# A change to a kernel

A Trainium2 kernel in Tile for eight cores. Each change is traced through the code before it is run; then its result is given, and at the end why.

## The inputs

From the reference program:

~~~python
kernel_name = 'mk_decoder_postln_d1_seqx_r8_0b9aef'
~~~

The reference program's inputs, by name, type and shape, before any split over the cores:

~~~text
x: bfloat16 [16, 256, 128]
ctx_1024: bfloat16 [16, 1601, 128]
L0_attn_Wr: bfloat16 [128, 128]
L0_attn_Wk: bfloat16 [128, 128]
L0_attn_Wv: bfloat16 [128, 128]
L0_attn_Wo: bfloat16 [128, 128]
L0_attn_decay: bfloat16 [128]
L0_attn_ln_w: bfloat16 [128]
L0_xattn_Wq: bfloat16 [128, 1024]
L0_xattn_bq: bfloat16 [1024]
L0_xattn_Wk: bfloat16 [128, 1024]
L0_xattn_bk: bfloat16 [1024]
L0_xattn_Wv: bfloat16 [128, 1024]
L0_xattn_bv: bfloat16 [1024]
L0_xattn_Wo: bfloat16 [1024, 128]
L0_xattn_bo: bfloat16 [128]
L0_ffn_Wr: bfloat16 [128, 8]
L0_ffn_W1: bfloat16 [8, 128, 512]
L0_ffn_W2: bfloat16 [8, 512, 128]
~~~

## The kernel

This version passes the check below.

~~~python
import ml_dtypes
import numpy as np
from concourse import mybir
import concourse.bass as bass
AF = mybir.ActivationFunctionType
OP = mybir.AluOpType
AX = mybir.AxisListType
BF = mybir.dt.bfloat16
F32 = mybir.dt.float32
U32 = mybir.dt.uint32
I32 = mybir.dt.int32
PSUM = bass.MemoryType.PSUM
P = 128
NU = 4
NCH = 13
H = 16
E = 8
LK = 1601
GROUPS = [list(range(8))]
DEN_MIN = 1e-25
DEN_MAX = 1e25
def input_shard_spec():
    return {}
def kernel(tc, ins, outs):
    nc = tc.nc
    out = outs[0]
    ident_np = np.eye(P, dtype=np.float32)
    bf_np = np.concatenate([ident_np, np.triu(np.ones((P, P), np.float32), 1)], axis=1).astype(ml_dtypes.bfloat16)
    consts_np = np.concatenate([ident_np, np.tile(np.arange(E, dtype=np.float32)[None], (P, 1))], axis=1)
    lower_np = np.repeat((np.arange(8)[None, :] < np.arange(8)[:, None]).astype(np.float32), E, axis=1)
    bf_d = nc.inline_tensor(bf_np, name="bf_tab")
    consts_d = nc.inline_tensor(consts_np, name="consts_tab")
    lower_d = nc.inline_tensor(lower_np, name="lower_tab")
    from contextlib import ExitStack
    with ExitStack() as es:
        sb = es.enter_context(tc.tile_pool(name="sb", bufs=1))
        wk = es.enter_context(tc.tile_pool(name="wk", bufs=2))
        ep = es.enter_context(tc.tile_pool(name="ep", bufs=19))
        hp = es.enter_context(tc.tile_pool(name="hp", bufs=4))
        psS = es.enter_context(tc.tile_pool(name="psS", bufs=2, space=PSUM))
        psO = es.enter_context(tc.tile_pool(name="psO", bufs=1, space=PSUM))
        psM = es.enter_context(tc.tile_pool(name="psM", bufs=3, space=PSUM))
        pid = nc.sync.partition_id()
        cvec = sb.tile([P, 2], BF, name="cvec")
        nc.sync.dma_start(out=cvec[:, 0:1], in_=ins["L0_attn_decay"][:].rearrange("(p o) -> p o", o=1))
        wa = sb.tile([P, 4, P], BF, name="wa")
        bfc = sb.tile([P, 2 * P], BF, name="bfc")
        nc.scalar.dma_start(out=wa[:, 0, :], in_=ins["L0_attn_Wk"][:, :])
        nc.scalar.dma_start(out=wa[:, 1, :], in_=ins["L0_attn_Wv"][:, :])
        nc.scalar.dma_start(out=wa[:, 2, :], in_=ins["L0_attn_Wr"][:, :])
        nc.scalar.dma_start(out=bfc[:], in_=bf_d[:, :])
        pid = nc.sync.partition_id()
        xs = sb.tile([P, NU, P], BF, name="xs")
        def load_x(b):
            nc.sync.dma_start(
                out=xs[:, 2 * b:2 * b + 2, :],
                in_=ins["x"][bass.ds(pid + 8 * b, 1), :, :].rearrange("o (u p) d -> p (o u) d", p=P),
            )
        cn = []
        for b in range(2):
            t = sb.tile([P, NCH, P], BF, name=f"cn{b}")
            nc.gpsimd.memset(t[64:128, 12, :], 0.0)
            cn.append(t)
        def load_ctx(b):
            nc.sync.dma_start(
                out=cn[b][:, 0:12, :],
                in_=ins["ctx_1024"][bass.ds(pid + 8 * b, 1), 0:1536, :].rearrange("o (p j) d -> p (o j) d", j=12),
            )
            nc.sync.dma_start(
                out=cn[b][0:65, 12, :],
                in_=ins["ctx_1024"][bass.ds(pid + 8 * b, 1), 1536:1601, :].rearrange("o p d -> p (o d)"),
            )
        wq = sb.tile([P, 1024], BF, name="wq")
        wkk = sb.tile([P, 1024], BF, name="wkk")
        wv = sb.tile([P, 1024], BF, name="wv")
        wo = sb.tile([P, 8, P], BF, name="wo")
        bqv = sb.tile([P, 16], BF, name="bqv")
        bo = sb.tile([1, P], BF, name="bo")
        wr = sb.tile([P, E], BF, name="wr")
        consts = sb.tile([P, P + E], F32, name="consts")
        lower = sb.tile([P, 64], F32, name="lower")
        w1 = sb.tile([P, E, 512], BF, name="w1")
        w2 = sb.tile([P, E, 4, P], BF, name="w2")
        load_x(0)
        nc.sync.dma_start(out=wa[:, 3, :], in_=ins["L0_attn_Wo"][:, :])
        nc.sync.dma_start(out=wq[:], in_=ins["L0_xattn_Wq"][:, :])
        nc.sync.dma_start(out=wkk[:], in_=ins["L0_xattn_Wk"][:, :])
        nc.sync.dma_start(out=cvec[:, 1:2], in_=ins["L0_attn_ln_w"][:].rearrange("(p o) -> p o", o=1))
        load_ctx(0)
        with nc.allow_non_contiguous_dma(reason="bias columns"):
            nc.sync.dma_start(out=bqv[:, 0:8], in_=ins["L0_xattn_bq"][:].rearrange("(c p) -> p c", p=P))
        nc.sync.dma_start(out=wv[:], in_=ins["L0_xattn_Wv"][:, :])
        load_x(1)
        load_ctx(1)
        nc.sync.dma_start(out=wo[:], in_=ins["L0_xattn_Wo"][:, :].rearrange("(c p) d -> p c d", p=P))
        with nc.allow_non_contiguous_dma(reason="bias columns"):
            nc.sync.dma_start(out=bqv[:, 8:16], in_=ins["L0_xattn_bv"][:].rearrange("(c p) -> p c", p=P))
        nc.sync.dma_start(out=bo[:], in_=ins["L0_xattn_bo"][:].rearrange("(o p) -> o p", o=1))
        nc.sync.dma_start(out=wr[:], in_=ins["L0_ffn_Wr"][:, :])
        nc.sync.dma_start(out=consts[:], in_=consts_d[:, :])
        nc.sync.dma_start(out=lower[:], in_=lower_d[bass.ds(pid, 1), :].to_broadcast([P, 64]))
        nc.sync.dma_start(out=w1[:], in_=ins["L0_ffn_W1"][:, :, :].rearrange("e d f -> d e f"))
        nc.sync.dma_start(out=w2[:], in_=ins["L0_ffn_W2"][:, :, :].rearrange("e (p c) d -> p e c d", c=4))
        identb = bfc[:, 0:P]
        ub = bfc[:, P:2 * P]
        identf = consts[:, 0:P]
        iota8 = consts[:, P:P + E]
        warm = sb.tile([P, 1], F32, name="warm")
        nc.vector.memset(warm[:], 0.0)
        nc.scalar.activation(warm[:], warm[:], AF.Tanh)
        onesb = sb.tile([P, P], BF, name="onesb")
        nc.vector.memset(onesb[:], 1.0)
        wkB = sb.tile([P, 8, 2, P], BF, name="wkB")
        nc.vector.memset(wkB[0:64, :, 1, :], 0.0)
        nc.vector.memset(wkB[64:128, :, 0, :], 0.0)
        onesf = sb.tile([P, P], F32, name="onesf")
        nc.gpsimd.memset(onesf[:], 1.0)
        meanb = sb.tile([P, 1], BF, name="meanb")
        nc.gpsimd.memset(meanb[:], 1.0 / 128)
        mhalf = sb.tile([P, 4], F32, name="mhalf")
        nc.gpsimd.memset(mhalf[:], -0.5)
        zf = sb.tile([P, 256], F32, name="zf")
        nc.gpsimd.memset(zf[:], 0.0)
        xT = sb.tile([P, NU * P], BF, name="xT")
        def x_turn(b):
            pt = psM.tile([P, 1024], BF, tag="m", name="pt")
            for k in range(2):
                nc.tensor.transpose(pt[:, k * P:(k + 1) * P], xs[:, 2 * b + k, :], identb)
            nc.vector.tensor_copy(xT[:, b * 256:b * 256 + 256], pt[:, 0:256])
        asum = sb.tile([P, 4], F32, name="asum")
        s4 = sb.tile([P, 4], F32, name="s4")
        hs = sb.tile([P, 8], F32, name="hs")
        wq3 = sb.tile([P, 4, P], BF, name="wq3")
        waT = sb.tile([P, 4, P], BF, name="waT")
        def tern_scale(i0, i1):
            nc.vector.tensor_reduce(out=asum[:, i0:i1], in_=wa[:, i0:i1, :], axis=AX.X, op=OP.add, apply_absolute_value=True)
            nc.vector.tensor_scalar(s4[:, i0:i1], asum[:, i0:i1], 1.0 / 128, 1e-5, OP.mult, OP.max)
            nc.vector.tensor_scalar(hs[:, i0:i1], s4[:, i0:i1], 0.5, None, OP.mult)
            nc.vector.tensor_scalar(hs[:, 4 + i0:4 + i1], s4[:, i0:i1], -0.5, None, OP.mult)
        def tern(i):
            neg = wk.tile([P, P], BF, tag="neg", name="neg")
            nc.vector.tensor_scalar(neg[:], wa[:, i, :], hs[:, 4 + i:5 + i], None, OP.is_lt)
            nc.vector.scalar_tensor_tensor(wq3[:, i, :], wa[:, i, :], hs[:, i:i + 1], neg[:], OP.is_gt, OP.subtract)
        def tern_turn(i0, i1):
            pt = psM.tile([P, 1024], BF, tag="m", name="pt")
            for i in range(i0, i1):
                nc.tensor.transpose(pt[:, i * P:(i + 1) * P], wq3[:, i, :], identb)
            return pt
        def tern_put(pt, i0, i1):
            nc.vector.tensor_copy(waT[:, i0:i1, :].rearrange("p a b -> p (a b)"), pt[:, i0 * P:i1 * P])
        dec = sb.tile([P, 1], F32, name="dec")
        decc = sb.tile([P, 1], F32, name="decc")
        dth = sb.tile([P, 1], F32, name="dth")
        gs = sb.tile([P, 256], F32, name="gs")
        nc.vector.memset(gs[:, 0:1], 1e10)
        skv = sb.tile([P, 1], F32, name="skv")
        lnwf = sb.tile([P, 1], F32, name="lnwf")
        sobc = sb.tile([P, P], F32, name="sobc")
        def decay0():
            nc.scalar.activation(dth[:], cvec[:, 0:1], AF.Tanh, scale=0.5)
            nc.vector.tensor_scalar(dec[:], dth[:], 0.5, 0.5, OP.mult, OP.add)
            nc.vector.tensor_scalar(decc[:], dec[:], 1e-7, None, OP.max)
            nc.vector.tensor_tensor_scan(gs[:, 1:P], decc[:].to_broadcast([P, P - 1]), zf[:, 1:P], 1e10, OP.mult, OP.add)
        def decay1():
            nc.vector.tensor_tensor_scan(gs[:, P:256], decc[:].to_broadcast([P, P]), zf[:, 0:P], gs[:, P - 1:P], OP.mult, OP.add)
        zhi = [sb.tile([P, P], BF, name=f"zhi{u}") for u in range(NU)]
        zsq = [sb.tile([P, P], BF, name=f"zsq{u}") for u in range(NU)]
        sts = {}
        def rwkv_mm(u):
            s = slice(u * P, (u + 1) * P)
            pkv = psM.tile([P, 512], F32, tag="m", name="pkv")
            for i in range(3):
                nc.tensor.matmul(pkv[:, i * P:(i + 1) * P], lhsT=waT[:, i, :], rhs=xT[:, s], start=(i == 0), stop=(i == 2))
            return pkv
        def rwkv_ew(u, pkv, mid=None):
            gsl = gs[:, (u % 2) * P:(u % 2 + 1) * P]
            kg = wk.tile([P, P], F32, tag="kg", name="kg")
            nc.vector.scalar_tensor_tensor(kg[:], gsl, 1.0, pkv[:, 0:P], OP.min, OP.mult)
            kv = wk.tile([P, P], F32, tag="kv", name="kv")
            nc.vector.scalar_tensor_tensor(kv[:], pkv[:, P:2 * P], skv[:], kg[:], OP.mult, OP.mult)
            rth = wk.tile([P, P], F32, tag="rth", name="rth")
            nc.scalar.activation(rth[:], pkv[:, 2 * P:3 * P], AF.Tanh, scale=hs[:, 2:3])
            rl = wk.tile([P, P], F32, tag="rl", name="rl")
            nc.scalar.activation(rl[:], rth[:], AF.Identity, scale=lnwf[:], bias=lnwf[:])
            if mid:
                mid()
            st = wk.tile([P, P], F32, tag="st", name="st")
            ini = 0.0 if u % 2 == 0 else sts[u - 1][:, P - 1:P]
            nc.vector.tensor_tensor_scan(st[:], decc[:].to_broadcast([P, P]), kv[:], ini, OP.mult, OP.add)
            sts[u] = st
            zz = wk.tile([P, P], BF, tag="zz", name="zz")
            nc.vector.scalar_tensor_tensor(zz[:], rth[:], 1.0, st[:], OP.add, OP.mult)
            nc.vector.tensor_tensor(zsq[u][:], zz[:], zz[:], OP.mult)
            nc.vector.tensor_tensor(zhi[u][:], rl[:], st[:], OP.mult)
        def rwkv(u):
            rwkv_ew(u, rwkv_mm(u))
        def layernorm(dst, src, tag, mid=None):
            st6 = wk.tile([P, 6], F32, tag="st6", name="st6")
            nc.vector.bn_stats(st6[:], src)
            mv = wk.tile([P, 2], F32, tag="mv", name="mv")
            nc.vector.bn_aggr(mv[:], st6[:])
            rstd = wk.tile([P, 1], F32, tag="rstd", name="rstd")
            ve = wk.tile([P, 1], F32, tag="ve", name="ve")
            nc.vector.tensor_scalar(ve[:], mv[:, 1:2], 1e-5, None, OP.add)
            nc.gpsimd.tensor_tensor(rstd[:], ve[:], mhalf[:, 0:1], OP.pow)
            if mid:
                mid()
            for d in dst:
                nc.vector.tensor_scalar(d, src, mv[:, 0:1], rstd[:], OP.subtract, OP.mult)
        x1 = [sb.tile([P, P], F32, name=f"x1_{u}") for u in range(NU)]
        x1y = [sb.tile([P, P], F32, name=f"x1y_{u}") for u in range(NU)]
        x1T = [sb.tile([P, P], BF, name=f"x1T_{u}") for u in range(NU)]
        x1bs = {}
        def attn_out(u, mid1=None, mid2=None):
            pa = psM.tile([P, 512], F32, tag="m", name="pa")
            nc.tensor.matmul(pa[:, P:P + 1], lhsT=zsq[u][:], rhs=meanb[:], start=True, stop=False)
            nc.tensor.matmul(pa[:, 0:P], lhsT=zhi[u][:], rhs=waT[:, 3, :], start=False, stop=True)
            ms = wk.tile([P, 1], F32, tag="ms", name="ms")
            nc.vector.tensor_scalar(ms[:], pa[:, P:P + 1], 1e-6, None, OP.add)
            rr = wk.tile([P, 1], F32, tag="rr", name="rr")
            nc.gpsimd.tensor_tensor(rr[:], ms[:], mhalf[:, 0:1], OP.pow)
            if mid1:
                mid1()
            t1 = wk.tile([P, P], F32, tag="t1", name="t1")
            nc.vector.scalar_tensor_tensor(t1[:], pa[:, 0:P], rr[:], sobc[:], OP.mult, OP.mult)
            t2 = wk.tile([P, P], F32, tag="t2", name="t2")
            nc.vector.tensor_tensor(t2[:], t1[:], xs[:, u, :], OP.add)
            x1b = wk.tile([P, P], BF, tag="x1b", name="x1b")
            layernorm([x1b[:], x1[u][:]], t2[:], "a", mid2)
            x1bs[u] = x1b
        def attn_turn(u):
            p2 = psM.tile([P, 1024], BF, tag="m", name="p2")
            nc.tensor.transpose(p2[:, 0:P], x1bs[u][:], identb)
            nc.vector.tensor_copy(x1T[u][:], p2[:, 0:P])
        wqT = sb.tile([P, 8, P], BF, name="wqT")
        def wq_turn():
            pt = psS.tile([P, 2048], BF, tag="sc", name="pt")
            for c in range(8):
                nc.tensor.transpose(pt[:, c * P:(c + 1) * P], wq[:, c * P:(c + 1) * P], identb)
            nc.scalar.copy(wqT[:].rearrange("p a b -> p (a b)"), pt[:, 0:1024])
        def wk_turn():
            pt = psS.tile([P, 2048], BF, tag="sc", name="pt")
            for c in range(8):
                nc.tensor.transpose(pt[:, c * P:(c + 1) * P], wkk[:, c * P:(c + 1) * P], identb)
            return pt
        def wk_put(pt, k):
            r = slice(64 * k, 64 * k + 64)
            nc.scalar.copy(wkB[r, :, k, :], pt[r, 0:1024].rearrange("p (a b) -> p a b", a=8))
        aw = sb.tile([P, H, P], BF, name="aw")
        def make_A(c):
            pa4 = psS.tile([P, 1024], F32, tag="sc", name="pa4")
            for k in range(4):
                nc.tensor.matmul(
                    pa4[:, k * 256:(k + 1) * 256], lhsT=wqT[:, c + k, :],
                    rhs=wkB[:, c + k, :, :].rearrange("p a b -> p (a b)"), start=(k % 2 == 0), stop=(k % 2 == 1),
                )
            nc.scalar.copy(aw[:, 2 * c:2 * c + 8, :].rearrange("p a b -> p (a b)"), pa4[:])
        qbias = sb.tile([P, H], F32, name="qbias")
        def make_qbias():
            pb = psM.tile([P, 512], F32, tag="m", name="pb")
            for h in range(H):
                nc.tensor.matmul(pb[:, h:h + 1], lhsT=wkB[:, h // 2, h % 2, :], rhs=bqv[:, h // 2:h // 2 + 1], start=(h == 0), stop=(h == H - 1))
            nc.vector.tensor_copy(qbias[:], pb[:, 0:H])
        cT = [sb.tile([P, NCH * P], BF, name=f"cT{b}") for b in range(2)]
        V = [[sb.tile([P, H, 65], BF, name=f"V{b}_{j}") for j in range(NCH)] for b in range(2)]
        for b in range(2):
            for j in range(NCH):
                if j < 12:
                    nc.gpsimd.memset(V[b][j][:, :, 64], 1.0)
                else:
                    nc.gpsimd.memset(V[b][j][:, :, 64], 0.0)
                    nc.gpsimd.memset(V[b][j][0:65, :, 64], 1.0)
        def ctx_T(b, part, eng):
            j0, j1 = ((0, 7), (7, 13))[part]
            p3 = psM.tile([P, 1024], BF, tag="m", name="p3")
            for j in range(j0, j1):
                nc.tensor.transpose(p3[:, (j - j0) * P:(j - j0 + 1) * P], cn[b][:, j, :], identb)
            if eng == "act":
                nc.scalar.copy(cT[b][:, j0 * P:j1 * P], p3[:, 0:(j1 - j0) * P])
            else:
                nc.vector.tensor_copy(cT[b][:, j0 * P:j1 * P], p3[:, 0:(j1 - j0) * P])
        def v_half(b, j, hh, eng, pool=None, tag="m"):
            pv2 = (pool or psM).tile([P, 512], F32, tag=tag, name="pv2")
            nc.tensor.matmul(pv2[:], lhsT=cT[b][:, j * P:(j + 1) * P], rhs=wv[:, hh * 512:(hh + 1) * 512], start=True, stop=True)
            src = pv2[:].rearrange("p (h d) -> p h d", d=64)
            dst = V[b][j][:, hh * 8:(hh + 1) * 8, 0:64]
            if eng == "act":
                nc.scalar.copy(dst, src)
            else:
                nc.vector.tensor_copy(dst, src)
        ybias = sb.tile([P, P], F32, name="ybias")
        yrow = sb.tile([1, P], F32, name="yrow")
        def make_yrow():
            pby = psM.tile([P, 512], F32, tag="m", name="pby")
            for c in range(8):
                nc.tensor.matmul(pby[0:1, 0:P], lhsT=bqv[:, 8 + c:9 + c], rhs=wo[:, c, :], start=(c == 0), stop=False)
            nc.tensor.matmul(pby[0:1, 0:P], lhsT=onesb[0:1, 0:1], rhs=bo[:], start=False, stop=True)
            nc.vector.tensor_copy(yrow[:], pby[0:1, 0:P])
        def make_ybias():
            pby = psM.tile([P, 512], F32, tag="m", name="pby")
            nc.tensor.matmul(pby[:, 0:P], lhsT=onesf[0:1, :], rhs=yrow[:], start=True, stop=True)
            nc.vector.tensor_copy(ybias[:], pby[:, 0:P])
        def x1_bias(u):
            nc.gpsimd.tensor_tensor(x1y[u][:], x1[u][:], ybias[:], OP.add)
        den = sb.tile([P, NU, H], F32, name="den")
        x2 = [sb.tile([P, P], F32, name=f"x2_{u}") for u in range(NU)]
        oh = [sb.tile([P, E], F32, name=f"oh_{u}") for u in range(NU)]
        ohb = [sb.tile([P, E], BF, name=f"ohb_{u}") for u in range(NU)]
        ptok = [sb.tile([P, 1], F32, name=f"ptok_{u}") for u in range(NU)]
        rnk = [sb.tile([P, E], F32, name=f"rnk_{u}") for u in range(NU)]
        acc = [sb.tile([P, P], F32, name=f"acc_{u}") for u in range(NU)]
        wrf = sb.tile([P, E], F32, name="wrf")
        obs = {}
        def finish_group(u, g, po):
            osb = wk.tile([P, 260], F32, tag="osb", name="osb")
            nc.vector.tensor_copy(osb[:], po[:, 0:260])
            o4 = osb[:].rearrange("p (h d) -> p h d", d=65)
            rd = wk.tile([P, 4], F32, tag="rd", name="rd")
            nc.vector.reciprocal(rd[:], o4[:, :, 64])
            ob = wk.tile([P, 4, 64], BF, tag="ob", name="ob")
            nc.vector.tensor_tensor(ob[:], o4[:, :, 0:64], rd[:].unsqueeze(2).to_broadcast([P, 4, 64]), OP.mult)
            nc.gpsimd.tensor_copy(den[:, u, 4 * g:4 * g + 4], o4[:, :, 64])
            obs[u, g] = ob
        def turn_group(u, g):
            ob = obs.pop((u, g))
            p4 = psM.tile([P, 1024], BF, tag="m", name="p4")
            for k in range(2):
                nc.tensor.transpose(p4[:, k * P:(k + 1) * P], ob[:, 2 * k:2 * k + 2, :].rearrange("p a b -> p (a b)"), identb)
            nc.vector.tensor_copy(OTs[u][:, 2 * g:2 * g + 2, :].rearrange("p a b -> p (a b)"), p4[:, 0:2 * P])
        qTs, OTs, xTbs = {}, {}, {}
        def qgroup(u, g):
            if g == 0:
                qTs[u] = wk.tile([P, H, P], BF, tag="qT", name="qT")
            pq = psM.tile([P, 512], F32, tag="m", name="pq")
            for k in range(4):
                nc.tensor.matmul(pq[:, k * P:(k + 1) * P], lhsT=aw[:, 4 * g + k, :], rhs=x1T[u][:], start=(k == 0), stop=(k == 3))
            nc.vector.tensor_tensor(
                qTs[u][:, 4 * g:4 * g + 4, :], pq[:].rearrange("p (a b) -> p a b", a=4),
                qbias[:, 4 * g:4 * g + 4].unsqueeze(2).to_broadcast([P, 4, P]), OP.add,
            )
        pos = {}
        def scores(u, i, between):
            b = u // 2
            S = psS.tile([P, 1024], F32, tag="sc", name="S")
            bus = (2 * i, 2 * i + 1)
            for k, bu in enumerate(bus):
                g, j = divmod(bu, NCH)
                nc.tensor.matmul(
                    S[:, k * 512:(k + 1) * 512], lhsT=cT[b][:, j * P:(j + 1) * P],
                    rhs=qTs[u][:, 4 * g:4 * g + 4, :].rearrange("p a b -> p (a b)"), start=True, stop=True,
                )
                if k == 0:
                    between()
            Et = ep.tile([P, 1024], BF, tag="E", name="Et")
            nc.scalar.activation(Et[:], S[:], AF.Exp, scale=0.125)
            return [(u, Et, k, bu) for k, bu in enumerate(bus)]
        def av(item):
            u, Et, k, bu = item
            b = u // 2
            g, j = divmod(bu, NCH)
            if j == 0:
                pos[g] = psO.tile([P, 512], F32, tag="o", name="po")
                if g == 0:
                    OTs[u] = wk.tile([P, 8, P], BF, tag="OT", name="OT")
            po = pos[g]
            for h in range(4):
                nc.tensor.matmul(
                    po[:, h * 65:(h + 1) * 65], lhsT=Et[:, k * 512 + h * P:k * 512 + (h + 1) * P],
                    rhs=V[b][j][:, 4 * g + h, :], start=(j == 0 and h == 0), stop=(j == NCH - 1 and h == 3),
                )
            if j == NCH - 1:
                finish_group(u, g, po)
        def post(u):
            py = psM.tile([P, 512], F32, tag="m", name="py")
            for c in range(8):
                nc.tensor.matmul(py[:, 0:P], lhsT=OTs[u][:, c, :], rhs=wo[:, c, :], start=(c == 0), stop=(c == 7))
            t2 = wk.tile([P, P], F32, tag="t2", name="t2")
            nc.vector.tensor_tensor(t2[:], py[:, 0:P], x1y[u][:], OP.add)
            layernorm([x2[u][:]], t2[:], "x")
        xTfs = {}
        def x2_turn(u):
            p5 = psM.tile([P, 512], F32, tag="m", name="p5")
            nc.tensor.transpose(p5[:, 0:P], x2[u][:], identf)
            xTf = wk.tile([P, P], F32, tag="xTf", name="xTf")
            nc.vector.tensor_copy(xTf[:], p5[:, 0:P])
            xTb = wk.tile([P, P], BF, tag="xTb", name="xTb")
            nc.vector.tensor_copy(xTb[:], xTf[:])
            xTbs[u], xTfs[u] = xTb, xTf
        def route(u):
            xTf = xTfs[u]
            p6 = psM.tile([P, 512], F32, tag="m", name="p6")
            nc.tensor.matmul(p6[:, 0:E], lhsT=xTf[:], rhs=wrf[:], start=True, stop=True)
            lg = wk.tile([P, E], F32, tag="lg", name="lg")
            nc.vector.tensor_copy(lg[:], p6[:, 0:E])
            m8 = wk.tile([P, E], F32, tag="m8", name="m8")
            nc.vector.max(m8[:], lg[:])
            i8 = wk.tile([P, E], U32, tag="i8", name="i8")
            nc.vector.max_index(i8[:], m8[:], lg[:])
            fi = wk.tile([P, 1], F32, tag="fi", name="fi")
            nc.vector.tensor_copy(fi[:], i8[:, 0:1])
            nc.vector.tensor_scalar(oh[u][:], iota8, fi[:], None, OP.is_equal)
            nc.vector.tensor_copy(ohb[u][:], oh[u][:])
            nm = wk.tile([P, 1], F32, tag="nm", name="nm")
            nc.vector.tensor_scalar(nm[:], m8[:, 0:1], -1.0, None, OP.mult)
            ex = wk.tile([P, E], F32, tag="ex", name="ex")
            se = wk.tile([P, 1], F32, tag="se", name="se")
            nc.scalar.activation(ex[:], lg[:], AF.Exp, bias=nm[:], accum_out=se[:])
            nc.vector.reciprocal(ptok[u][:], se[:])
        def rank(u):
            p7 = psM.tile([P, 512], F32, tag="m", name="p7")
            first = u % 2 == 0
            nc.tensor.matmul(p7[:, 0:E], lhsT=ub, rhs=ohb[u][:], start=True, stop=first)
            if not first:
                nc.tensor.matmul(p7[:, 0:E], lhsT=onesb[:], rhs=ohb[u - 1][:], start=False, stop=True)
            nc.vector.tensor_copy(rnk[u][:], p7[:, 0:E])
        def ffn_mm2(u, e, hb, pool, tag):
            pz = pool.tile([P, 512], F32, tag=tag, name="pz")
            for c in range(4):
                nc.tensor.matmul(pz[:, 0:P], lhsT=hb[:, c * P:(c + 1) * P], rhs=w2[:, e, c, :], start=(c == 0), stop=(c == 3))
            if e == 0:
                nc.vector.tensor_scalar(acc[u][:], pz[:, 0:P], oh[u][:, 0:1], None, OP.mult)
            else:
                nc.vector.scalar_tensor_tensor(acc[u][:], pz[:, 0:P], oh[u][:, e:e + 1], acc[u][:], OP.mult, OP.add)
        def ffn_mm1(u, e, dst):
            w1e = w1[:, e, :].rearrange("p (f c) -> p c f", c=4)
            for c in range(4):
                nc.tensor.matmul(dst[:, c * P:(c + 1) * P], lhsT=w1e[:, c, :], rhs=xTbs[u][:], start=(c == 0), stop=(c == 3))
        hbs_ = {}
        def ffn1(u, e, eng="dve"):
            ph = psM.tile([P, 512], F32, tag="m", name="ph")
            ffn_mm1(u, e, ph[:])
            hb = wk.tile([P, 512], BF, tag="hb", name="hb")
            if eng == "act":
                nc.scalar.activation(hb[:], ph[:], AF.Relu)
            else:
                nc.vector.tensor_scalar(hb[:], ph[:], 0.0, None, OP.max)
            hbs_[u, e] = hb
        def ffn2(u, e):
            ffn_mm2(u, e, hbs_.pop((u, e)), psM, "m")
        def ffn_tail(u):
            hbs = []
            for e2 in range(4):
                ph = psS.tile([P, 1024], F32, tag="sc", name="ph")
                for k in range(2):
                    ffn_mm1(u, 2 * e2 + k, ph[:, k * 512:(k + 1) * 512])
                for k in range(2):
                    hb = hp.tile([P, 512], BF, tag="hbt", name="hbt")
                    if k == 0:
                        nc.scalar.activation(hb[:], ph[:, 0:512], AF.Relu)
                    else:
                        nc.vector.tensor_scalar(hb[:], ph[:, 512:1024], 0.0, None, OP.max)
                    hbs.append(hb)
                if e2 > 0:
                    for k in range(2):
                        e = 2 * e2 - 2 + k
                        ffn_mm2(u, e, hbs[e], psM, "m")
            for e in (6, 7):
                ffn_mm2(u, e, hbs[e], psM, "m")
        low3 = lower[:].rearrange("p (r e) -> p r e", e=E)
        allc = [sb.tile([P, 8, E + 1], F32, name=f"allc{b}") for b in range(2)]
        tot0 = sb.tile([P, E], F32, name="tot0")
        def counts(b):
            cnt = wk.tile([P, E + 1], F32, tag="cnt", name="cnt")
            p8 = psM.tile([P, 512], F32, tag="m", name="p8")
            nc.tensor.matmul(p8[:, E:E + 1], lhsT=onesb[:], rhs=bads[b][:], start=True, stop=False)
            for k in range(2):
                nc.tensor.matmul(p8[:, 0:E], lhsT=onesb[:], rhs=ohb[2 * b + k][:], start=False, stop=(k == 1))
            nc.vector.tensor_copy(cnt[:], p8[:, 0:E + 1])
            return cnt
        bads = [sb.tile([P, 1], BF, name=f"bads{b}") for b in range(2)]
        def check_range(b):
            d2 = den[:, 2 * b:2 * b + 2, :].rearrange("p a b -> p (a b)")
            okh = wk.tile([P, 2 * H], F32, tag="okh", name="okh")
            nc.vector.tensor_scalar(okh[:], d2, DEN_MAX, None, OP.is_le)
            okb = wk.tile([P, 2 * H], F32, tag="okb", name="okb")
            oks = wk.tile([P, 1], F32, tag="oks", name="oks")
            nc.vector.scalar_tensor_tensor(okb[:], d2, DEN_MIN, okh[:], OP.is_ge, OP.mult, accum_out=oks[:])
            nc.vector.tensor_scalar(bads[b][:], oks[:], -1.0, 2.0 * H, OP.mult, OP.add)
        def send_counts(b, cnt):
            with tc.collective(replica_groups=GROUPS, shared_outs=[allc[b][:]], sems=1) as cc:
                (rs,) = cc.sems
                cc.remote_dma_broadcast_einops(allc[b][:], cnt[:], remote_sem=rs, repeat="R p f -> S p R f")
                cc.wait_inc(rs, 16, acquire=[allc[b][:]])
        mine = [sb.tile([P, 2, P], BF, name=f"mine{b}") for b in range(2)]
        every = [sb.tile([P, 8, 256], BF, name=f"every{b}") for b in range(2)]
        pre = [sb.tile([P, E], F32, name=f"pre{b}") for b in range(2)]
        def prefix(b):
            ml = wk.tile([P, 8, E], F32, tag="ml", name="ml")
            nc.vector.tensor_tensor(ml[:], allc[b][:, :, 0:E], low3, OP.mult)
            nc.vector.tensor_reduce(out=pre[b][:], in_=ml[:].rearrange("p r e -> p e r"), axis=AX.X, op=OP.add)
            if b == 0:
                nc.vector.tensor_reduce(out=tot0[:], in_=allc[0][:, :, 0:E].rearrange("p r e -> p e r"), axis=AX.X, op=OP.add)
            else:
                nc.vector.tensor_tensor(pre[1][:], pre[1][:], tot0[:], OP.add)
        kps = {}
        def keep(u):
            rk = wk.tile([P, E], F32, tag="rk", name="rk")
            nc.vector.tensor_tensor(rk[:], rnk[u][:], pre[u // 2][:], OP.add)
            rt = wk.tile([P, 1], F32, tag="rt", name="rt")
            rj = wk.tile([P, E], F32, tag="rj", name="rj")
            nc.vector.scalar_tensor_tensor(rj[:], rk[:], 1.0, oh[u][:], OP.mult, OP.mult, accum_out=rt[:])
            kps[u] = wk.tile([P, 1], F32, tag=f"kp{u}", name=f"kp{u}")
            nc.vector.tensor_scalar(kps[u][:], rt[:], 512.0, ptok[u][:], OP.is_lt, OP.mult)
        def final(u):
            b, k = divmod(u, 2)
            t2 = wk.tile([P, P], F32, tag="t2", name="t2")
            nc.vector.scalar_tensor_tensor(t2[:], acc[u][:], kps[u][:], x2[u][:], OP.mult, OP.add)
            layernorm([mine[b][:, k, :]], t2[:], "f")
        def gather(b):
            with tc.collective(replica_groups=GROUPS, shared_outs=[every[b][:]], sems=1) as cc:
                (rs2,) = cc.sems
                cc.remote_dma_broadcast_einops(every[b][:], mine[b][:].rearrange("p u d -> p (u d)"), remote_sem=rs2, repeat="R p f -> S p R f")
                cc.wait_inc(rs2, 16, acquire=[every[b][:]])
            for r4 in range(2):
                nc.sync.dma_start(
                    out=out[8 * b + 4 * r4:8 * b + 4 * r4 + 4, :, :].rearrange("r (t p) d -> p (r t) d", p=P),
                    in_=every[b][:, 4 * r4:4 * r4 + 4, :].rearrange("p r (t d) -> p (r t) d", t=2),
                )
        ENG = mybir.EngineType
        def spin(n, w=512):
            pw = psO.tile([P, 512], F32, tag="o", name="pw")
            for _ in range(n):
                nc.tensor.matmul(pw[:, 0:w], lhsT=wkB[:, 0, 0, :], rhs=wkB[:, 0:4, :, :].rearrange("p a b c -> p (a b c)")[:, 0:w], start=True, stop=True)
        with tc.manual_schedule(engines={ENG.PE, ENG.Activation, ENG.DVE}):
            tern_scale(0, 3)
            x_turn(0)
            for i in range(3):
                tern(i)
            wq_turn()
            pt = tern_turn(0, 3)
            nc.vector.scalar_tensor_tensor(skv[:], s4[:, 0:1], 0.5, s4[:, 1:2], OP.mult, OP.mult)
            tern_scale(3, 4)
            tern_put(pt, 0, 3)
            ptk = wk_turn()
            decay0()
            nc.vector.tensor_copy(lnwf[:], cvec[:, 1:2])
            pkv = rwkv_mm(0)
            dg = sb.tile([P, P], F32, name="dg")
            nc.gpsimd.tensor_scalar(dg[:], identb, s4[:, 3:4], None, OP.mult)
            rwkv_ew(0, pkv, lambda: tern(3))
            pt = tern_turn(3, 4)
            wk_put(ptk, 0)
            wk_put(ptk, 1)
            pso = psM.tile([P, 512], F32, tag="m", name="pso")
            nc.tensor.matmul(pso[:, 0:P], lhsT=onesf[:], rhs=dg[:], start=True, stop=True)
            tern_put(pt, 3, 4)
            nc.vector.tensor_copy(sobc[:], pso[:, 0:P])
            attn_out(0, lambda: ctx_T(0, 0, "dve"), lambda: ctx_T(0, 1, "dve"))
            make_A(0)
            attn_turn(0)
            make_qbias()
            qgroup(0, 0)
            make_A(4)
        fills = {}
        def at(step, fn):
            fills.setdefault(step, []).append(fn)
        V0_END = 16
        for k in range(2 * NCH):
            at(k * V0_END // (2 * NCH), lambda k=k: v_half(0, k // 2, k % 2, "act" if k % 3 == 0 else "dve", *((psO, "o") if k % 4 == 3 else (psM, "m"))))
        for g in range(1, 4):
            at(5 * g - 2, lambda g=g: qgroup(0, g))
        at(4, lambda: decay1())
        at(4, lambda: rwkv(1))
        at(9, lambda: attn_out(1))
        at(14, lambda: attn_turn(1))
        for g in range(4):
            at((20, 23, 29, 36)[g], lambda g=g: qgroup(1, g))
        at(22, lambda: ctx_T(1, 0, "dve"))
        at(24, lambda: ctx_T(1, 1, "dve"))
        for k in range(2 * NCH):
            at(30 + k * 24 // (2 * NCH), lambda k=k: v_half(1, k // 2, k % 2, "dve" if k % 3 == 0 else "act"))
        at(19, lambda: nc.vector.tensor_copy(wrf[:], wr[:]))
        at(25, make_yrow)
        at(27, make_ybias)
        for u in range(2):
            at(28, lambda u=u: x1_bias(u))
        at(24, lambda: x_turn(1))
        at(27, lambda: rwkv(2))
        at(30, lambda: rwkv(3))
        at(33, lambda: attn_out(2))
        at(38, lambda: attn_turn(2))
        at(36, lambda: attn_out(3))
        at(41, lambda: attn_turn(3))
        for u in range(2, 4):
            at(44, lambda u=u: x1_bias(u))
        for u in (2, 3):
            for g in range(4):
                at(26 * u - 8 + 6 * g, lambda u=u, g=g: qgroup(u, g))
        def after_unit(u, t):
            at(t + 5, lambda: post(u))
            at(t + 9, lambda: x2_turn(u))
            at(t + 11, lambda: route(u))
            at(t + 14, lambda: rank(u))
            every_ = 2 if u < 2 else 1
            for e in range(E):
                at(t + 12 + every_ * e, lambda e=e: ffn1(u, e, "act" if u == 0 or e % 4 == 3 else "dve"))
                at(t + 13 + every_ * e, lambda e=e: ffn2(u, e))
            if u == 1:
                at(t + 16, lambda: check_range(0))
                at(t + 17, lambda: cn0.update(c=counts(0)))
                at(t + 17, lambda: send_counts(0, cn0["c"]))
                at(t + 30, lambda: (prefix(0), keep(0), keep(1)))
                at(t + 32, lambda: (final(0), final(1)))
                at(t + 35, lambda: gather(0))
        cn0 = {}
        pend = []
        todo = []
        def fill_one():
            if todo:
                todo.pop(0)()
        def av_one(step):
            u, Et, k, bu = pend[0]
            av(pend.pop(0))
            g, j = divmod(bu, NCH)
            if j == NCH - 1:
                at(step + 2, lambda: turn_group(u, g))
                if g == 3 and u < 3:
                    after_unit(u, step)
        with tc.manual_schedule(engines={ENG.PE, ENG.Activation}):
            for step in range(26 * NU):
                todo += fills.pop(step, [])
                pend += scores(step // 26, step % 26, fill_one)
                if step < V0_END:
                    n = 0
                else:
                    n = min(4, max(0, len(pend) - 4))
                if n == 0:
                    fill_one()
                for _ in range(n):
                    av_one(step)
                    fill_one()
                while len(todo) > 1:
                    fill_one()
            step = 26 * NU
            while pend:
                av_one(step)
                todo += fills.pop(step, [])
                fill_one()
                step += 1
            while fills or todo:
                todo += fills.pop(step, [])
                while todo:
                    fill_one()
                step += 1
        post(3)
        x2_turn(3)
        route(3)
        rank(3)
        check_range(1)
        send_counts(1, counts(1))
        ffn_tail(3)
        prefix(1)
        keep(2)
        keep(3)
        final(2)
        final(3)
        gather(1)
        flg = sb.tile([P, 2], F32, name="flg")
        for b in range(2):
            nc.vector.tensor_reduce(out=flg[:, b:b + 1], in_=allc[b][:, :, E], axis=AX.X, op=OP.add)
        flgi = sb.tile([P, 1], I32, name="flgi")
        nc.vector.tensor_tensor(flgi[:], flg[:, 0:1], flg[:, 1:2], OP.add)
        def attention_max(u):
            b = u // 2
            for g in range(4):
                qgroup(u, g)
            Ob = sb.tile([P, H, 64], BF, tag="Obm", name="Ob")
            with tc.For_i(0, H, 1) as h:
                qh = wk.tile([P, P], BF, tag="qh", name="qh")
                nc.vector.tensor_copy(qh[:], qTs[u][:, bass.ds(h, 1), :].rearrange("p a b -> p (a b)"))
                m2 = wk.tile([P, 2], F32, tag="m2m", name="m2")
                Ss = []
                for k in range(2):
                    S = psS.tile([P, 1024], F32, tag="sc", name="S")
                    w = 1024 if k == 0 else LK - 1024
                    for c in range(0, w, 512):
                        n = min(512, w - c)
                        nc.tensor.matmul(S[:, c:c + n], lhsT=qh[:], rhs=cT[b][:, k * 1024 + c:k * 1024 + c + n], start=True, stop=True)
                    nc.vector.tensor_reduce(out=m2[:, k:k + 1], in_=S[:, 0:w], axis=AX.X, op=OP.max)
                    Ss.append((S, w))
                nm = wk.tile([P, 1], F32, tag="nmm", name="nm")
                nc.vector.tensor_tensor(nm[:], m2[:, 0:1], m2[:, 1:2], OP.max)
                nc.vector.tensor_scalar(nm[:], nm[:], -0.125, None, OP.mult)
                Em = cn[0][:].rearrange("p a b -> p (a b)")
                nc.vector.memset(Em[:, LK:NCH * P], 0.0)
                for k, (S, w) in enumerate(Ss):
                    nc.scalar.activation(Em[:, k * 1024:k * 1024 + w], S[:, 0:w], AF.Exp, bias=nm[:], scale=0.125)
                ET = cn[1][:].rearrange("p a b -> p (a b)")
                for j0, j1 in ((0, 7), (7, 13)):
                    p3 = psM.tile([P, 1024], BF, tag="m", name="p3")
                    for j in range(j0, j1):
                        nc.tensor.transpose(p3[:, (j - j0) * P:(j - j0 + 1) * P], Em[:, j * P:(j + 1) * P], identb)
                    nc.vector.tensor_copy(ET[:, j0 * P:j1 * P], p3[:, 0:(j1 - j0) * P])
                po = psO.tile([P, 512], F32, tag="o", name="po")
                for j in range(NCH):
                    vh = wk.tile([P, 65], BF, tag="vhm", name="vh")
                    nc.vector.tensor_copy(vh[:], V[b][j][:, bass.ds(h, 1), :].rearrange("p a b -> p (a b)"))
                    nc.tensor.matmul(po[:, 0:65], lhsT=ET[:, j * P:(j + 1) * P], rhs=vh[:], start=(j == 0), stop=(j == NCH - 1))
                rd = wk.tile([P, 1], F32, tag="rdm", name="rd")
                nc.vector.reciprocal(rd[:], po[:, 64:65])
                nc.vector.tensor_scalar(Ob[:, bass.ds(h, 1), :].rearrange("p a b -> p (a b)"), po[:, 0:64], rd[:], None, OP.mult)
            OTs[u] = wk.tile([P, 8, P], BF, tag="OT", name="OT")
            p4 = psM.tile([P, 1024], BF, tag="m", name="p4")
            for k in range(8):
                nc.tensor.transpose(p4[:, k * P:(k + 1) * P], Ob[:, 2 * k:2 * k + 2, :].rearrange("p a b -> p (a b)"), identb)
            nc.vector.tensor_copy(OTs[u][:].rearrange("p a b -> p (a b)"), p4[:])
        outside = nc.values_load(flgi[0:1, 0:1], min_val=0, max_val=1 << 20)
        with tc.If(outside > 0):
            for u in range(NU):
                attention_max(u)
                post(u)
                x2_turn(u)
                route(u)
                rank(u)
                ffn_tail(u)
            for b in range(2):
                send_counts(b, counts(b))
                prefix(b)
                for k in range(2):
                    keep(2 * b + k)
                    final(2 * b + k)
                gather(b)
~~~

## The check

Each version is built for the chip and then run in the instruction-level simulator with its race detector on. The run must end, and the outputs must be finite and agree with the reference within bounds. A version can fail by a data race, a semaphore race, a deadlock, NaN or inf, wrong values, a read of memory that it has not written, or a refusal by the build. The simulator fills memory that was never written with NaN and refuses most reads of bytes that still belong to an earlier tile. Tile gives a tile its slot at its first write; tiles of one tag take their slots in the order in which the code first writes them, while other ready work may be reordered; a deadlock over slots is found when the kernel is built.

## Change 1, to the kernel above

~~~diff
--- before.py
+++ after.py
@@ -35,7 +35,7 @@
     with ExitStack() as es:
         sb = es.enter_context(tc.tile_pool(name="sb", bufs=1))
         wk = es.enter_context(tc.tile_pool(name="wk", bufs=2))
-        ep = es.enter_context(tc.tile_pool(name="ep", bufs=19))
+        ep = es.enter_context(tc.tile_pool(name="ep", bufs=8))
         hp = es.enter_context(tc.tile_pool(name="hp", bufs=4))
         psS = es.enter_context(tc.tile_pool(name="psS", bufs=2, space=PSUM))
         psO = es.enter_context(tc.tile_pool(name="psO", bufs=1, space=PSUM))
@@ -110,6 +110,8 @@
         nc.scalar.activation(warm[:], warm[:], AF.Tanh)
         onesb = sb.tile([P, P], BF, name="onesb")
         nc.vector.memset(onesb[:], 1.0)
+        spn = sb.tile([P, 512], BF, name="spn")
+        nc.vector.memset(spn[:], 0.0)
         wkB = sb.tile([P, 8, 2, P], BF, name="wkB")
         nc.vector.memset(wkB[0:64, :, 1, :], 0.0)
         nc.vector.memset(wkB[64:128, :, 0, :], 0.0)
@@ -156,8 +158,9 @@
         skv = sb.tile([P, 1], F32, name="skv")
         lnwf = sb.tile([P, 1], F32, name="lnwf")
         sobc = sb.tile([P, P], F32, name="sobc")
+        def decay_th():
+            nc.scalar.activation(dth[:], cvec[:, 0:1], AF.Tanh, scale=0.5)
         def decay0():
-            nc.scalar.activation(dth[:], cvec[:, 0:1], AF.Tanh, scale=0.5)
             nc.vector.tensor_scalar(dec[:], dth[:], 0.5, 0.5, OP.mult, OP.add)
             nc.vector.tensor_scalar(decc[:], dec[:], 1e-7, None, OP.max)
             nc.vector.tensor_tensor_scan(gs[:, 1:P], decc[:].to_broadcast([P, P - 1]), zf[:, 1:P], 1e10, OP.mult, OP.add)
@@ -255,6 +258,14 @@
                     rhs=wkB[:, c + k, :, :].rearrange("p a b -> p (a b)"), start=(k % 2 == 0), stop=(k % 2 == 1),
                 )
             nc.scalar.copy(aw[:, 2 * c:2 * c + 8, :].rearrange("p a b -> p (a b)"), pa4[:])
+        def make_A_half(c):
+            pa2 = psM.tile([P, 512], F32, tag="m", name="pa2")
+            for k in range(2):
+                nc.tensor.matmul(
+                    pa2[:, k * 256:(k + 1) * 256], lhsT=wqT[:, c + k, :],
+                    rhs=wkB[:, c + k, :, :].rearrange("p a b -> p (a b)"), start=(k == 0), stop=(k == 1),
+                )
+            nc.scalar.copy(aw[:, 2 * c:2 * c + 4, :].rearrange("p a b -> p (a b)"), pa2[:])
         qbias = sb.tile([P, H], F32, name="qbias")
         def make_qbias():
             pb = psM.tile([P, 512], F32, tag="m", name="pb")
@@ -437,9 +448,9 @@
             hbs_[u, e] = hb
         def ffn2(u, e):
             ffn_mm2(u, e, hbs_.pop((u, e)), psM, "m")
-        def ffn_tail(u):
-            hbs = []
-            for e2 in range(4):
+        def ffn_tail(u, first=0):
+            hbs = [None] * (2 * first)
+            for e2 in range(first, 4):
                 ph = psS.tile([P, 1024], F32, tag="sc", name="ph")
                 for k in range(2):
                     ffn_mm1(u, 2 * e2 + k, ph[:, k * 512:(k + 1) * 512])
@@ -450,7 +461,7 @@
                     else:
                         nc.vector.tensor_scalar(hb[:], ph[:, 512:1024], 0.0, None, OP.max)
                     hbs.append(hb)
-                if e2 > 0:
+                if e2 > first:
                     for k in range(2):
                         e = 2 * e2 - 2 + k
                         ffn_mm2(u, e, hbs[e], psM, "m")
@@ -520,43 +531,54 @@
         def spin(n, w=512):
             pw = psO.tile([P, 512], F32, tag="o", name="pw")
             for _ in range(n):
-                nc.tensor.matmul(pw[:, 0:w], lhsT=wkB[:, 0, 0, :], rhs=wkB[:, 0:4, :, :].rearrange("p a b c -> p (a b c)")[:, 0:w], start=True, stop=True)
+                nc.tensor.matmul(pw[:, 0:w], lhsT=spn[:, 0:P], rhs=spn[:, 0:w], start=True, stop=True)
+        V_PRE = 8
         with tc.manual_schedule(engines={ENG.PE, ENG.Activation, ENG.DVE}):
+            spin(8)
+            decay_th()
             tern_scale(0, 3)
             x_turn(0)
             for i in range(3):
                 tern(i)
+            spin(2)
             wq_turn()
             pt = tern_turn(0, 3)
             nc.vector.scalar_tensor_tensor(skv[:], s4[:, 0:1], 0.5, s4[:, 1:2], OP.mult, OP.mult)
-            tern_scale(3, 4)
+            decay0()
             tern_put(pt, 0, 3)
             ptk = wk_turn()
-            decay0()
             nc.vector.tensor_copy(lnwf[:], cvec[:, 1:2])
+            tern_scale(3, 4)
             pkv = rwkv_mm(0)
             dg = sb.tile([P, P], F32, name="dg")
             nc.gpsimd.tensor_scalar(dg[:], identb, s4[:, 3:4], None, OP.mult)
+            wk_put(ptk, 0)
             rwkv_ew(0, pkv, lambda: tern(3))
+            wk_put(ptk, 1)
+            ctx_T(0, 0, "act")
             pt = tern_turn(3, 4)
-            wk_put(ptk, 0)
-            wk_put(ptk, 1)
+            ctx_T(0, 1, "act")
             pso = psM.tile([P, 512], F32, tag="m", name="pso")
             nc.tensor.matmul(pso[:, 0:P], lhsT=onesf[:], rhs=dg[:], start=True, stop=True)
             tern_put(pt, 3, 4)
             nc.vector.tensor_copy(sobc[:], pso[:, 0:P])
-            attn_out(0, lambda: ctx_T(0, 0, "dve"), lambda: ctx_T(0, 1, "dve"))
+            attn_out(0)
             make_A(0)
+            for k in range(4):
+                v_half(0, k, 0, "act")
             attn_turn(0)
             make_qbias()
             qgroup(0, 0)
-            make_A(4)
+            for k in range(4, V_PRE):
+                v_half(0, k, 0, "act")
         fills = {}
         def at(step, fn):
             fills.setdefault(step, []).append(fn)
-        V0_END = 16
-        for k in range(2 * NCH):
-            at(k * V0_END // (2 * NCH), lambda k=k: v_half(0, k // 2, k % 2, "act" if k % 3 == 0 else "dve", *((psO, "o") if k % 4 == 3 else (psM, "m"))))
+        halves = [(j, hh) for hh in range(2) for j in range(NCH)]
+        for i, (j, hh) in enumerate(halves[V_PRE:]):
+            at(i, lambda j=j, hh=hh: v_half(0, j, hh, "dve"))
+        at(3, lambda: make_A_half(4))
+        at(6, lambda: make_A_half(6))
         for g in range(1, 4):
             at(5 * g - 2, lambda g=g: qgroup(0, g))
         at(4, lambda: decay1())
@@ -567,8 +589,8 @@
             at((20, 23, 29, 36)[g], lambda g=g: qgroup(1, g))
         at(22, lambda: ctx_T(1, 0, "dve"))
         at(24, lambda: ctx_T(1, 1, "dve"))
-        for k in range(2 * NCH):
-            at(30 + k * 24 // (2 * NCH), lambda k=k: v_half(1, k // 2, k % 2, "dve" if k % 3 == 0 else "act"))
+        for i, (j, hh) in enumerate(halves):
+            at(26 + i * 34 // (2 * NCH), lambda i=i, j=j, hh=hh: v_half(1, j, hh, "act" if i % 3 == 0 else "dve"))
         at(19, lambda: nc.vector.tensor_copy(wrf[:], wr[:]))
         at(25, make_yrow)
         at(27, make_ybias)
@@ -591,10 +613,9 @@
             at(t + 9, lambda: x2_turn(u))
             at(t + 11, lambda: route(u))
             at(t + 14, lambda: rank(u))
-            every_ = 2 if u < 2 else 1
-            for e in range(E):
-                at(t + 12 + every_ * e, lambda e=e: ffn1(u, e, "act" if u == 0 or e % 4 == 3 else "dve"))
-                at(t + 13 + every_ * e, lambda e=e: ffn2(u, e))
+            for e in range(E if u < 2 else 4):
+                at(t + 12 + 2 * e, lambda e=e: ffn1(u, e, "act" if e % 4 == 3 else "dve"))
+                at(t + 14 + 2 * e, lambda e=e: ffn2(u, e))
             if u == 1:
                 at(t + 16, lambda: check_range(0))
                 at(t + 17, lambda: cn0.update(c=counts(0)))
@@ -620,10 +641,7 @@
             for step in range(26 * NU):
                 todo += fills.pop(step, [])
                 pend += scores(step // 26, step % 26, fill_one)
-                if step < V0_END:
-                    n = 0
-                else:
-                    n = min(4, max(0, len(pend) - 4))
+                n = max(0, len(pend) - 4)
                 if n == 0:
                     fill_one()
                 for _ in range(n):
@@ -643,6 +661,7 @@
                     fill_one()
                 step += 1
         post(3)
+        ffn_tail(2, 2)
         x2_turn(3)
         route(3)
         rank(3)
~~~

### Trace

1. The diff, in order.
   - `ep` goes from 19 to 8 slots of tag "E".
   - New SBUF tile `spn` [128,512] bf16, memset by VectorE.
   - `decay0` loses its Tanh to `decay_th` (`dth`).
   - New `make_A_half` uses psM tag "m" and writes four heads of `aw`.
   - `ffn_tail(u, first=0)` gains a start index; it touches `hbs`, tag "hbt", and psS "sc".
   - `spin` now reads `spn`; it is called twice and takes psO tag "o".
   - The prologue is reordered. `ctx_T(0, ·)` moves to ScalarE and eight `v_half` calls join the prologue. `make_A(4)` leaves it.
   - V fills for both batches follow `halves`, hh-major. psO no longer hosts `v_half`.
   - FFN fills run at stride 2, with only 4 experts for u=2.
   - `n` becomes `max(0, len(pend) - 4)` from step 0.
   - `ffn_tail(2, 2)` is added after `post(3)`.

2. Do eight E slots suffice? `scores` adds two items per step. Step 0 leaves 2 and step 1 leaves 4, so n=0 at both. Step 2 reaches 6, so n=2. From there step s consumes bu 2s-4 and 2s-3 (counting across units). At most 6 items wait, in three Et tiles. Et of step 8 wants the slot of step 0, whose reads are written at step 2. Eight suffice. SBUF use falls, since 11 slots of 2 KiB go and 1 KiB comes.

3. `spin`. `nc.vector.memset(spn[:], 0.0)` writes all 512 columns before the block. The operands are `spn[:, 0:P]` and `spn[:, 0:w]`, both bf16 SBUF, and the output is 512 fp32, one bank. Nobody reads `pw`, so its release depends only on its matmuls. `spin(2)` and later `po` follow those on the one "o" slot. Every matmul has `start=True`, and `po` begins with start at `j == 0 and h == 0`, so no stale bit survives in its bank.

4. `decay0` and the moved scales. `decay_th()` is the first ScalarE instruction of the block and writes `dth`. `decay0` reads it later in the code. `skv` reads `s4[:, 0:2]`, written by `tern_scale(0, 3)`. `tern_scale(3, 4)` now follows `lnwf`; its readers are `dg` (`s4[:, 3:4]`) and `tern(3)` (`hs[:, 3:4]`, `hs[:, 7:8]`), both later. `rl` reads `lnwf` after its copy. All are written first.

5. Can prologue slots close a cycle, with PE, ACT and DVE all held to code order? The psM tiles in order are x_turn pt (1), tern pt (2), pkv (3), p3 (4), pt (5), p3 (6), pso (7), pa (8), four pv2 (9–12), p2 (13), pb (14), pq (15), four pv2 (16–19).
   - Tile 4 needs 1: its DVE copy is early.
   - Tile 5 needs 2: `tern_put(pt, 0, 3)` stands before it.
   - Tile 6 needs 3: kg, kv and rth are in `rwkv_ew`, before it.
   - Tile 7 needs 4: the ACT copy of `ctx_T(0, 0, "act")` is before it. ACT ahead of it has `wk_put(ptk, 0)`, rth, rl, `wk_put(ptk, 1)`, none waiting on tile 7.
   - Tile 8 needs 5: `tern_put(pt, 3, 4)` is before `attn_out(0)`.
   - Tile 9 needs 6 (ACT copy); 10 needs 7 (`sobc`); 11 needs 8 (`ms`, `t1`). Later ones are freed by their own copies.

   Every slot wait points backwards in the code, so there is no cycle.

6. psS in the prologue: wq pt, ptk, then pa4. pa4 takes the wq slot, freed by the copy to `wqT`. `make_A(0)` reads `wkB`, and both `wk_put` calls precede it. No wait points forward.

7. Is `aw` complete when read? `make_A(0)` gives heads 0–7. `make_A_half(4)` at step 3 writes `aw[:, 8:12]`, and `make_A_half(6)` at step 6 writes `aw[:, 12:16]`. `qgroup(0, 2)` is at 8 and `qgroup(0, 3)` at 13. `while len(todo) > 1` leaves at most one call over, in order. Within `pa2`, k=0 has start and k=1 lands in clear bits of other columns. By the Trainium skill's PSUM page, first_mm clears the whole bank's bits and a later matmul overwrites where the bit is clear, so the halves come out right. Scores reach bu 13, 26, 39 at steps 6, 13, 19, after their `qgroup`. At step 13, bu 26 uses group 2, made at step 8.

8. Is V written before `av` reads it, now that `av` begins at step 2? The prologue writes (j=0..7, hh=0). Fills put (8,0) at step 0, (12,0) at 4, (0,1) at 5, (12,1) at 17. Group 0 reads j=8 at step 6, and group 1 stays in hh=0. Group 2 starts with bu 26 at step 15 and reads j=12 (bu 38) at step 21, after 17. Its j=10 is bu 36 at step 20, written at 15. For batch 1, index i is at 26+34i//26: hh=0 ends at 41 and hh=1 at 58. Unit 2 `av` starts at step 54 and its group 2 at 67. `ctx_T(1, ·)` at 22 and 24 precedes step 26. Column 64 comes from the gpsimd memsets. Each read has its writer, traced earlier.

9. With `av` earlier, are the downstream fills still ordered? Units end at bu 51, 103 and 155, steps 27, 53, 79. `post(0)` is at 32; `x1_bias` is at 28, after `make_ybias` at 27. `route(0)` at 38 follows `wrf` at 19. `post(1)` is at 58, and `post(2)` at 84 with its `x1_bias` at 44. `turn_group` runs two steps after each group, so the last is at t+2, before t+5. `po` is copied by `finish_group` before the next group's first matmul. One `ob` is live at a time.

10. FFN fills and tag "hb" with two slots. `ffn1(e)` is at t+12+2e and `ffn2(e)` at t+14+2e; at a shared step `ffn2(e)` was appended before `ffn1(e+1)`. One hb is live. Unit 0 runs 39..55, unit 1 65..81, unit 2 91..99, without overlap. `final(1)` at t+32=85 follows `ffn2(1, 7)` at 81. No fill key falls behind `step`: the last `turn_group` keys lie ahead of the draining loops.

11. `ffn_tail(2, 2)`: `hbs = [None] * 4`, then e2=2 and 3 append indices 4..7. At e2=3 the calls are e=4,5, and afterwards 6,7; no None is read. Experts 0..3 were added at 93..99, with e=0 initialising `acc[2]`, so all eight add once. It uses `xTbs[2]`. Does `x2_turn(3)` steal that slot? xTb has two slots; u=3 takes the slot of u=1, and u=3 is written after this call in any case. Four "hbt" tiles fit the four slots. `ffn_tail(3)` and the fallback use first=0 with the old indices. `final(2)` comes after both.

12. `scores` runs `between()` with S half written. Could a fill take "sc"? `make_A_half`, `v_half` and `ctx_T` all take psM, and the psS functions stay outside the fills. The question closes on the "m" tag in `make_A_half`.

13. Weighing: no slot wait, missing writer or wrong index remains. The removed names `V0_END` and `every_` have no printed use left. The riskiest access is `av` reading group 2 of V[0] from step 15 while hh=1 is still being filled; it closes on `at(i, ...)`, which puts (12,1) at step 17 against a read at 21. The forecast is a pass.

Verdict before the run: it passes the check (chance of passing: 90 in 100).

### Result

The version passed the check.

## Why change 1 passed

A near version read memory that it had not written, or went out of bounds:

~~~text
concourse.bass_interp.WorkerFailure: Worker process crashed during simulation: 1 (exit code 1), 2 (exit code 1), 3 (exit code 1), 4 (exit code 1), 5 (exit code 1), 6 (exit code 1), 7 (exit code 1), 8 (exit code 1)
Worker 1 raised RuntimeError: Attempt to read data for sbuf tensor wkB_168 (id: 25) accessed memory that's partially uninitialized
(The other workers' errors are in this exception's `raised`, and on stderr.)
~~~

From that version to this one:

~~~diff
--- before.py
+++ after.py
@@ -111,4 +111,6 @@
         onesb = sb.tile([P, P], BF, name="onesb")
         nc.vector.memset(onesb[:], 1.0)
+        spn = sb.tile([P, 512], BF, name="spn")
+        nc.vector.memset(spn[:], 0.0)
         wkB = sb.tile([P, 8, 2, P], BF, name="wkB")
         nc.vector.memset(wkB[0:64, :, 1, :], 0.0)
@@ -530,5 +532,5 @@
             pw = psO.tile([P, 512], F32, tag="o", name="pw")
             for _ in range(n):
-                nc.tensor.matmul(pw[:, 0:w], lhsT=wkB[:, 0, 0, :], rhs=wkB[:, 0:4, :, :].rearrange("p a b c -> p (a b c)")[:, 0:w], start=True, stop=True)
+                nc.tensor.matmul(pw[:, 0:w], lhsT=spn[:, 0:P], rhs=spn[:, 0:w], start=True, stop=True)
         V_PRE = 8
         with tc.manual_schedule(engines={ENG.PE, ENG.Activation, ENG.DVE}):
~~~

The easiest place to break is `spin(8)`, the first call of the manually scheduled block, and `spin(2)` after it. Both are placed before either `wk_put`.

In the near version the spin matmul read `lhsT=wkB[:, 0, 0, :]` and the first 512 columns of `wkB[:, 0:4, :, :]`. At that point only two quarters of `wkB` had a writer: `wkB[0:64, :, 1, :]` and `wkB[64:128, :, 0, :]`, both zeroed by memset. The other two, `wkB[0:64, :, 0, :]` and `wkB[64:128, :, 1, :]`, are filled only by `wk_put(ptk, 0)` and `wk_put(ptk, 1)`, later in the block. The message says a read of `wkB` met memory that is "partially uninitialized". It does not name the reader, but the other readers of `wkB`, in `make_A`, `make_A_half` and `make_qbias`, follow both `wk_put` calls, and the repair that passed changes only the operands of the spin matmul; the reader is the spin matmul.

This version adds `nc.vector.memset(spn[:], 0.0)` over the whole [128, 512] tile and reads only `spn[:, 0:P]` and `spn[:, 0:w]`, with `w=512`. The deciding rule comes from the check's statement and the message: a plain matmul's read of unwritten memory is refused, even where the product is discarded.

The kernel before the change held the old `spin` body too; it was harmless there because no printed line calls `spin`.

The trace in hindsight. Step 3 decided it: the memset "writes all 512 columns", and the operands lie inside them. It did not set this against the old `wkB` operands, half of which would have been unwritten at `spin(8)`, and step 13 called the V read riskiest instead. The recount agrees there: (12,1) is queued at step 17 and read at step 21. The pass settles the doubts over eight E slots, the psM order of the prologue and the split of unit 2's experts for the simulator; nothing here was run on a chip.

To carry over. When a dummy matmul is called earlier than before, check that every byte of both operands is written ahead of that call, even if nobody reads its result; a tile zeroed only in parts does not qualify if an operand reaches bytes not yet written.
